# A change to a kernel

A Trainium2 kernel in raw Bass. Each change is traced through the code before it is run; then its result is given, and at the end why.

## The kernel

This version passes the check below. Parts that the changes do not touch are left out, as marked.

~~~python
from contextlib import ExitStack
import concourse.bass as bass
from concourse import mybir
F32 = mybir.dt.float32
U32 = mybir.dt.uint32
F16 = mybir.dt.float16
ALU = mybir.AluOpType
ACT = mybir.ActivationFunctionType
AX = mybir.AxisListType
P = 128
D = 128
HEADS, GROUPS, HD = 16, 4, 8
REP = HEADS // GROUPS
B, S = 4, 1024
TPB = S // P
TILES = B * TPB
WINDOW = 32
CT = 4
CN = CT * P
CHUNKS = TILES // CT
# ... lines 21 to 30 left out
def nth(steps, name):
    return steps.index(name) + 1
LAYERS = 2
SLOT_COLS = 2 * BANK
RING_SLOTS, PROB_SLOTS = 2, 6
# ... lines 36 to 41 left out
QUARTERS = PARTS * PARTS
TURNED = REP + 1
# ... lines 44 to 48 left out
SHARES = 3
FINAL = SHARES - 1
SHARE_CHUNKS = (4, 2, 2)
SHARE_TILES = tuple(CT * n for n in SHARE_CHUNKS)
TILES_SO_FAR = tuple(sum(SHARE_TILES[:n + 1]) for n in range(SHARES))
SHARE_FIRST = (0,) + TILES_SO_FAR[:-1]
POSITIONS = 2 * TILES + EXPERTS
SHARE_ENDS = tuple(2 * tiles - EXPERTS for tiles in TILES_SO_FAR[:-1]) + (POSITIONS,)
SHARE_BEGINS = (0,) + SHARE_ENDS[:-1]
SHARE_POSITIONS = tuple(end - begin for begin, end in zip(SHARE_BEGINS, SHARE_ENDS))
READY_POSITIONS = tuple(SHARE_BEGINS[FINAL] + EXPERTS * (part + 1) for part in range(FINAL)) + (POSITIONS,)
CAPACITY = TILES
X_BLOCKS = EXPERTS * CAPACITY + EXPERTS
LISTS = tuple(EXPERTS * (part + 1) for part in range(SHARES))
LATE = CHUNKS - 2
TO_ROW, FIRST_EXPERT, GAIN_AT, WEIGHT = range(D, D + 4)
ROW = D + 4
SCAN, ENDS = 8, 16
SHIFTS = tuple(tuple(2 ** n for n in range(6) if 2 ** n < tiles) for tiles in SHARE_TILES)
END_SHIFTS = tuple(tuple(2 ** n for n in range(6) if 2 ** n < entries) for entries in LISTS)
ROUTE = [(0, "route_add"), (1, "route_stats"), (2, "route_moments"), (4, "route_power"), (8, "route_token"), (10, "route_turn"), (12, "route_move"), (14, "route_logits"), (15, "route_bias")]
CHOOSE = [(17, "choose_exp"), (18, "choose", "prob"), (19, "choose", "first"), (20, "choose", "second"),
# ... lines 71 to 75 left out
SEND = [(SENDS_FROM + i * 3 // 2, "send", i) for i in range(2 * SHARE_TILES[0])]
INSIDE = [CHOOSE + SEND,
          CHOOSE[:1] + [(17, "choose", "prob"), (17, "choose", "first"), (20, "choose", "second"), (20, "choose", "third"),
# ... lines 79 to 82 left out
P_DVE = [["one_plus", "prob", "top1", "is1", "place1", "first1", "mark", "pick1", "others",
# ... lines 84 to 87 left out
         *(["mid_left", "mid_first", "third_from"] if part == FINAL else []), *(["rest"] if part else []),
         *(["early_over", "early"] if part < FINAL else []),
         *(f"ends{n}" for n in END_SHIFTS[part]), "start", "gap", "jump", "past", "leap", "block", "place", "row",
         "owners", "expert", "weights_at", "table", *(["clipped", "newly"] if part < FINAL else []),
         *(["taken_first", "taken_rest"] if 0 < part < FINAL else [])] for part in range(SHARES)]
# ... lines 93 to 97 left out
PREPARE = [(0, "square"), (2, "sum"), (3, "invert"), (4, "refine"), (5, "scale"), (8, "turn_tokens"),
# ... lines 99 to 117 left out
CONSTANTS = sum(CONSTANT_SIZES)
# ... lines 119 to 121 left out
FILL_PAIRS = [c * CT // 2 + pair for c in FILLED for pair in range(CT // 2)]
# ... lines 123 to 134 left out
        self.engine, self.steps, self.semaphore, self.value = engine, steps, semaphore, value
    def __call__(self, name, instruction, *operands):
        before = self.value(nth(self.steps, name) - 1)
# ... lines 138 to 142 left out
def choice_tiles(sb):
    most, positions, entries = max(SHARE_TILES), max(SHARE_POSITIONS), max(LISTS)
    v = {n: sb(f"route_{n}", [P, most, EXPERTS]) for n in
         ("prob", "is_", "place", "pick1", "others", "pick2", "picks", "slot")}
    v["logits"] = [sb(f"route_logits{part}", [P, SHARE_TILES[part], EXPERTS]) for part in range(SHARES)]
    v.update({n: sb(f"tops_{n}", [P, most]) for n in ("top1", "first", "top2", "total", "slot1", "slot2")})
    v["scan"] = [sb(f"scan{p}", [P, SCAN + most, EXPERTS]) for p in range(2)]
    v["ends"] = [sb(f"ends{p}", [P, ENDS + entries]) for p in range(2)]
    v.update(over=sb("over", [P, EXPERTS, TILES]), base=sb("base", [P, EXPERTS]), avail=sb("avail", [P, EXPERTS]),
             early=[sb(f"early{part}", [P, EXPERTS]) for part in range(FINAL)], early_left=sb("early_left", [P, EXPERTS]), taken=sb("taken", [P, entries + 1]),
# ... lines 153 to 155 left out
def choose(dve, st, v, part, p_dve, ranked, stage):
    step = Steps(dve, P_DVE[part], p_dve, lambda n: n)
    tiles, positions, begin, entries = SHARE_TILES[part], SHARE_POSITIONS[part], SHARE_BEGINS[part], LISTS[part]
    wide = lambda ap: ap.unsqueeze(2).to_broadcast([P, tiles, EXPERTS])
    per_tile = lambda ap: ap[:, 0:EXPERTS].unsqueeze(1).to_broadcast([P, tiles, EXPERTS])
    of_part = slice(SHARE_FIRST[part], SHARE_FIRST[part] + tiles)
# ... lines 162 to 164 left out
    top1, first, top2, total, slot1, slot2 = (
        v[n][:, 0:tiles] for n in ("top1", "first", "top2", "total", "slot1", "slot2"))
    scan, ends, rank = v["scan"], v["ends"], st["rank"]
    scanned = scan[len(SHIFTS[part]) % 2]
    index, marked, table, base = st["index"], st["marked"], st["table"], v["base"]
# ... lines 170 to 172 left out
    whole = int(part < FINAL)
    every = base[:].unsqueeze(2).to_broadcast([P, EXPERTS, begun])
    cum = ends[len(END_SHIFTS[part]) % 2]
    flat = v["past"][:] if part == FINAL else v["over"][:].rearrange("p e m -> p (e m)")
# ... lines 177 to 184 left out
    if stage == "first":
        step("is1", dve.tensor_tensor, is_, prob, wide(top1), ALU.is_equal)
        step("place1", dve.tensor_tensor, place, is_, per_tile(rank), ALU.mult)
        step("first1", dve.tensor_reduce, first, place, AX.X, ALU.max)
        step("mark", dve.tensor_scalar, marked[:, of_part, FIRST_EXPERT], first, -1.0, float(EXPERTS + 1), ALU.mult,
             ALU.add)
        step("pick1", dve.tensor_tensor, pick1, place, wide(first), ALU.is_equal)
# ... lines 192 to 196 left out
    if stage == "third":
        step("first2", dve.tensor_reduce, first, place, AX.X, ALU.max)
        step("pick2", dve.tensor_tensor, pick2, place, wide(first), ALU.is_equal)
# ... lines 200 to 216 left out
    if stage == "slot2":
        step("index1", dve.tensor_copy, index[:, of_part, 0], slot1)
        step("index2", dve.tensor_copy, index[:, of_part, 1], slot2)
    if stage == "blocks":
# ... lines 221 to 223 left out
        if part:
# ... lines 225 to 232 left out
            if part == FINAL:
# ... lines 234 to 239 left out
        if part < FINAL:
# ... lines 241 to 260 left out
    if stage == "experts":
# ... lines 262 to 264 left out
        if part < FINAL:
# ... lines 266 to 273 left out
    if stage == "weights":
        step("total", dve.tensor_tensor, total, top1, top2, ALU.add)
        step("inverse", dve.reciprocal, total, total)
        step("weight2", dve.tensor_tensor, marked[:, of_part, WEIGHT], top2, total, ALU.mult)
        step("gain", dve.tensor_tensor, top1, top1, top2, ALU.subtract)
        step("weight1", dve.tensor_tensor, marked[:, of_part, GAIN_AT], top1, total, ALU.mult)
def slot_order():
# ... lines 281 to 299 left out
    left = B * TPB - sum(len(v) for v in LOCAL_INSIDE.values())
# ... lines 301 to 305 left out
def attention_layers(nc, st):
# ... lines 307 to 313 left out
    for n, (tile, kt, pair, step) in enumerate(order):
        if kt is None:
            weighed_in.append((step + BAND_LAG, 0, n, tile, kt))
        elif pair:
# ... lines 318 to 356 left out
    before = {}
    for q in sorted(range(QTILES), key=first_weighed.get):
        before[q] = next((p for p in sorted(range(QTILES), key=first_weighed.get, reverse=True)
                          if bank_of[p] == bank_of[q] and first_weighed[p] < first_weighed[q]), None)
        assert before[q] is None or added_step[before[q]] <= first_weighed[q], (tiles[q], tiles[before[q]])
        assert q < 2 or added_step[q - 2] <= last_weighed[q]
    chosen_after = {sum(SHARE_CHUNKS[:part + 1]) - 1: part for part in range(FINAL)}
    part_of_chunk = [part for part in range(SHARES) for _ in range(SHARE_CHUNKS[part])]
# ... lines 365 to 375 left out
    def banks_of(starts, route_starts=()):
# ... lines 377 to 380 left out
        for s in sorted(beside):
            for chunk, *stage in beside[s]:
                if stage[0] not in SIDE_MOVES:
                    continue
                bank = free_from.index(min(free_from))
# ... lines 386 to 412 left out
    for first, entries in ((starts[-1], FILL), (slot_step[N - LAST_LOCALS], FILL_END)):
        for when, *stage in entries:
            fills.setdefault(first + when, []).append(stage)
    STEPS_ALL = range(min(beside), max(max(beside), max(fills), added_step[-1]) + 1)
    side_work = {s: sum(SIDE_WORK.get(stage[1], 0) for stage in beside.get(s, [])) + 2 * sum(weighings[w][1] is None for w in weigh_at.get(s, []))
# ... lines 418 to 425 left out
    with ExitStack() as ctx:
        def sb(name, shape, dt=F32):
            return ctx.enter_context(nc.sbuf_tensor(name, shape, dt))
        def ps(name, shape, dt=F32):
            return ctx.enter_context(nc.psum_tensor(name, shape, dt))
        def sem(name):
            return ctx.enter_context(nc.semaphore(name))
# ... lines 433 to 438 left out
        on = sb("on", [P, P // VW, REP, HD])
# ... lines 440 to 445 left out
        def scores_at(n, at_col, width):
            first = n % RING_SLOTS * SLOT_COLS + at_col
            return ps_s[:, first:first + width]
        def probs_at(n, at_col, width):
            first = n % PROB_SLOTS * SLOT_COLS + at_col
            return prob[:, first:first + width]
# ... lines 452 to 470 left out
        pairs = sb("pairs", [P, CT, TURNED, GROUPS, QUARTERS, HD], F16)
# ... lines 472 to 477 left out
        fill_gates, fill_silus, fill_ups, fill_hiddens, fill_downs, fill_moves, fill_adds = (
            sem(n) for n in ("fill_gates", "fill_silus", "fill_ups", "fill_hiddens", "fill_downs", "fill_moves", "fill_adds"))
        by_head = pairs[:].rearrange("p t s g i d -> p (t s g) i d")
        scored, exped, shut, banded, weighed = (sem(n) for n in ("scored", "exped", "shut", "banded", "weighed"))
        sums_turned, inverses, heads_ready, heads_turned, y_ready, added = (
            sem(n) for n in ("sums_turned", "inverses", "heads_ready", "heads_turned", "y_ready", "added"))
        squared, summed, logged, inverted = (sem(n) for n in ("squared", "summed", "logged", "inverted"))
        xn_ready, xt_turned, xt_ready, projected, rope, roped_ready = (
            sem(n) for n in ("xn_ready", "xt_turned", "xt_ready", "projected", "rope", "roped_ready"))
        head_squared, head_logged, head_inverted, norm, split, paired, turned, parts_out = (
            sem(n) for n in ("head_squared", "head_logged", "head_inverted", "norm", "split", "paired",
                             "turned", "parts_out"))
        values_turned, values_out, keys_out = (sem(n) for n in ("values_turned", "values_out", "keys_out"))
        rows_cleared = sem("rows_cleared")
        r_loaded, r_dve, r_powered, r_turned, r_moved, r_logits, route_made = (
            sem(n) for n in ("r_loaded", "r_dve", "r_powered", "r_turned", "r_moved", "r_logits",
                             "route_made"))
        p_dve, p_exped, p_ranked = (st[n] for n in ("p_dve", "p_exped", "p_ranked"))
        R_STEPS = (["sum"] + [f"stats{t}" for t in range(CT)] + [f"moments{t}" for t in range(CT)]
                   + ["var_eps"] + [f"token{t}" for t in range(CT)] + ["logit"])
        TOKEN = f"token{CT - 1}"
        values_zeroed, blocks_zeroed, values_cleared, band_made, cleared = (
            sem(n) for n in ("values_zeroed", "blocks_zeroed", "values_cleared", "band_made", "cleared"))
        def after(engine, semaphore, value):
            if value > 0:
                engine.wait_ge(semaphore, value)
# ... lines 504 to 507 left out
        def turn_value(k, j):
            return TURNS * k + (TURNS - 1, 0, 1).index(j) + 1
# ... lines 510 to 520 left out
        def fill_tokens(n):
            first = FILL_PAIRS[n] * 2 % CT
            return routed_tokens(FILL_PAIRS[n] * 2 // CT)[:, first:first + 2, :]
# ... lines 524 to 531 left out
        def side_ranks(chunk):
            tiles = SHARE_TILES[part_of_chunk[chunk_number[chunk]]]
# ... lines 534 to 555 left out
        def _(sp):
            for b in range(1, B):
                of = slice(b * TPB, (b + 1) * TPB)
                sp.dma_start(x[:, of, :], st["hidden_tiles"][:, of, :]).then_inc(st["x_loaded"][b], 16)
            for name in ("weights", "w_router", "bias", "constants", "ids"):
                source = st["expert_ins"][name]
                sp.dma_start(st[name][:], source if len(source.shape) > 1 else source.partition_broadcast(P)
                             ).then_inc(st["experts_loaded"], 16)
            blank = st["expert_ins"]["blank"].rearrange("(e p) d -> e (p d)", p=P)
            x_blocks = st["x_rows"].rearrange("(n p) d -> n (p d)", p=P)
            for e in range(EXPERTS):
                sp.wait_ge(scored, CLEAR_ROWS_EVERY * (e + 1))
                sp.dma_start(x_blocks[e * CAPACITY:(e + 1) * CAPACITY, :],
                             blank[e:e + 1, :].to_broadcast([CAPACITY, P * ROW])).then_inc(rows_cleared, 16)
            sp.dma_start(x_blocks[EXPERTS * CAPACITY:X_BLOCKS, :], blank[EXPERTS:2 * EXPERTS, :]).then_inc(rows_cleared, 16)
            for k, chunk in enumerate(ROUTED):
                after(sp, r_dve, route_value(k - 1, "sum"))
                sp.dma_start(r_in[:], st["hidden_tiles"][:, tiles_of(chunk), :]).then_inc(r_loaded, 16)
            sp.wait_ge(rows_cleared, 16 * ROWS_CLEARED)
        @block.gpsimd
        def _(pool):
            newest, sent = [], [0] * FINAL
            def issued(semaphore, value):
                newest[:] = [(semaphore, value)]
            def square(chunk, k):
# ... lines 581 to 583 left out
                elif b == 0 and c:
# ... lines 585 to 587 left out
                after(pool, summed, SUM * (k - 1) + 1)
# ... lines 589 to 591 left out
            def scale(chunk, k):
                pool.wait_ge(summed, SUM * (k + 1))
                after(pool, xt_turned, k)
# ... lines 595 to 597 left out
            def add(chunk, k):
                pool.wait_ge(rope, rope_value(k, 1, "sine_odd"))
                after(pool, norm, norm_value(k - 1, "normed"))
                pool.tensor_tensor(roped[:], roped[:], tsin[:], ALU.add).then_inc(roped_ready, 1)
                issued(roped_ready, k + 1)
            def square_heads(chunk, k):
                pool.wait_ge(roped_ready, k + 1)
                after(pool, split, SPLITS * k)
                pool.tensor_tensor(sqh[:], roped[:], roped[:], ALU.mult).then_inc(head_squared, 1)
                issued(head_squared, k + 1)
            def pair_parts(chunk, k):
                pool.wait_ge(split, SPLITS * (k + 1))
                for i in range(PARTS):
                    pool.tensor_copy(pairs[:, :, REP, :, PARTS + i, :], pairs[:, :, REP, :, 1 - i, :]
                                     ).then_inc(paired, 1)
                to_heads = pairs[:, :, 0:REP].rearrange("p t s g i d -> p t (s g) (i d)")
                pool.tensor_copy(to_heads[:, :, :, PARTS * HD:], to_heads[:, :, :, 0:PARTS * HD]).then_inc(paired, 1)
                issued(paired, PAIRINGS * (k + 1))
            def spread_keys(chunk, k):
# ... lines 617 to 621 left out
                for part in range(FINAL):
                    after(pool, st["dispatched"][part], sent[part])
# ... lines 624 to 670 left out
            def make_route():
# ... lines 672 to 679 left out
                pool.tensor_copy(st["marked"][:, :, TO_ROW], st["ids"][:]).then_inc(route_made, 1)
# ... lines 681 to 689 left out
            def send(chunk, k, i):
# ... lines 691 to 696 left out
                t, n = SHARE_FIRST[part] + i // 2, i % 2
                pool.indirect_dma_start(
                    st["x_rows"], bass.IndirectOffsetOnAxis(ap=st["index"][:, t, n:n + 1], axis=0), st["marked"][:, t, :], None
                ).then_inc(st["dispatched"][part], 16)
                sent[part] = 16 * (i + 1)
            def fill_hidden(n):
                pool.wait_ge(fill_silus, n + 1)
                pool.wait_ge(fill_ups, n + 1)
                after(pool, fill_downs, n - FILL_BUFFERS + 1)
# ... lines 706 to 710 left out
            def fill_added(n):
                pool.wait_ge(fill_moves, n + 1)
                if not n:
                    pool.wait_ge(st["dispatched"][0], 16 * 2 * SHARE_TILES[0])
# ... lines 715 to 735 left out
        def _(act):
            def invert(chunk, k):
                act.wait_ge(summed, SUM * k + 2)
                after(act, xn_ready, k)
# ... lines 740 to 765 left out
            def route_move(chunk, k):
# ... lines 767 to 769 left out
                else:
                    after(act, r_logits, k)
# ... lines 772 to 776 left out
            def fill_gated(n):
# ... lines 778 to 780 left out
                after(act, fill_hiddens, n - FILL_BUFFERS + 1)
# ... lines 782 to 793 left out
        def _(dve):
# ... lines 795 to 811 left out
            def move_tokens(chunk, k):
# ... lines 813 to 817 left out
                after(dve, projected, 2 * k)
                dve.tensor_scalar(xt[:], side_tokens(chunk), st["norm_w"][chunk[0]][:], None, ALU.mult
                                  ).then_inc(xt_ready, 1)
            def rotate(chunk, k, h):
# ... lines 822 to 825 left out
                after(dve, norm, norm_value(k - 1, "normed"))
# ... lines 827 to 841 left out
                if layer:
                    after(dve, values_turned, local_number[chunk])
# ... lines 844 to 875 left out
            def split_heads(chunk, k):
                dve.wait_ge(norm, norm_value(k, "normed"))
                after(dve, turned, TURNS * k)
# ... lines 879 to 882 left out
            def move_parts(chunk, k, j):
# ... lines 884 to 887 left out
                if j == TURNS - 1:
                    if layer:
                        after(dve, keys_out, GROUPS * local_number[chunk])
# ... lines 891 to 893 left out
                first = c * CN + j * 2 * P
                dve.tensor_copy(qs[b % QUERY_BATCHES][:, :, first:first + 2 * P], side_parts(chunk, j)).then_inc(parts_out, 1)
            def turn_sums(q):
                dve.wait_ge(weighed, tile_weighed[q])
                after(dve, heads_ready, q)
                dve.transpose(sums[:].rearrange("p r b v -> p (r b v)"), sums_bank(q).rearrange("p r q -> p (r q)")
                              ).then_inc(sums_turned, 1)
            def heads_of(q):
# ... lines 902 to 904 left out
                after(dve, heads_turned, q)
# ... lines 906 to 909 left out
                after(dve, y_ready, q - 1)
# ... lines 911 to 933 left out
            def route_add(chunk, k):
# ... lines 935 to 938 left out
                route_step(k)("sum", dve.tensor_tensor, of, of, r_in[:], ALU.add)
# ... lines 940 to 952 left out
            def route_bias(chunk, k):
# ... lines 954 to 957 left out
                first = k * CT - SHARE_FIRST[part]
                route_step(k)("logit", dve.tensor_tensor, choice["logits"][part][:, first:first + CT, :], side_logits(chunk),
# ... lines 960 to 969 left out
            at_every_step(attend, {"sum": sum_squares, "refine": refine_tokens, "move_tokens": move_tokens,
# ... lines 971 to 975 left out
        def _(pe):
# ... lines 977 to 1008 left out
            def turn_parts(chunk, k, j):
                pe.wait_ge(paired, PAIRINGS * (k + 1))
                take_side(bank_for[chunk, "turn_parts", j], parts_out, turn_value(k, j))
                if j == TURNS - 1:
                    for t in range(CT):
                        last = pe.transpose(side_keys(chunk)[:, t * P:(t + 1) * P],
                                            pairs[:, t, REP].rearrange("p g i d -> p (g i d)"), ident_half[:])
                else:
                    for t in range(2):
                        for r in range(REP):
                            last = pe.transpose(side_parts(chunk, j)[:, r, t * P:(t + 1) * P],
                                                pairs[:, 2 * j + t, r].rearrange("p g i d -> p (g i d)"), ident_half[:])
# ... lines 1021 to 1035 left out
            def choose_rank(chunk, k):
                pe.wait_ge(route_made, ROUTE_MADE)
                part = chosen_after[k]
                picks = choice["picks"][:, 0:SHARE_TILES[part], :]
# ... lines 1040 to 1043 left out
            def score(n, newest):
# ... lines 1045 to 1051 left out
                after(pe, exped, newest - RING_SLOTS + 1)
                if n == N - LAST_LOCALS:
                    pe.wait_ge(fill_ups, FILLS)
                if layer:
                    blocks = key_blocks(qt)
                    for m, (kb, at_query, width, at_col) in enumerate(blocks):
                        first = qt * P + at_query
                        last = pe.matmul(scores_at(n, at_col, REP * width).rearrange("p (r q) -> p r q", r=REP),
                                         kd[b % 2][:, kb, :], qs[b % QUERY_BATCHES][:, :, first:first + width], start=True,
# ... lines 1061 to 1070 left out
            def weigh(w):
# ... lines 1072 to 1076 left out
                elif kt == qt:
# ... lines 1078 to 1082 left out
                    if layer:
                        pe.wait_ge(values_out, GROUPS * (local_number[chunk] + 1))
                    else:
                        pe.wait_ge(rope, rope_value(chunk_number[chunk], 1, "values"))
                if q == QTILES - LAST_LOCALS:
                    pe.wait_ge(fill_moves, FILLS)
                if w == firsts[q] and bank_of[q] >= 2:
                    take_side(bank_of[q] - 2, added, q + 1)
                elif w == firsts[q] and before[q] is not None:
                    pe.wait_ge(added, before[q] + 1)
                if layer:
                    blocks = key_blocks(qt)
                    for m, (kb, at_query, width, at_col) in enumerate(blocks):
                        last = pe.matmul(bank[:, :, at_query:at_query + width], vd[b % 2][:, kb, :],
                                         probs_at(n, at_col, REP * width).rearrange("p (r q) -> p r q", r=REP),
                                         start=m == 0, stop=m == len(blocks) - 1)
                    last.then_inc(weighed, 1)
                    return
                for g in range(GROUPS):
                    last = pe.matmul(bank[g * VW:(g + 1) * VW, :, :], va[b % VALUE_BATCHES][:, kt, g, :],
                                     probs_at(n + g // 2, g % 2 * BANK, BANK).rearrange("p (r q) -> p r q", q=P),
                                     start=w == firsts[q], stop=w == lasts[q])
                last.then_inc(weighed, 1)
            def project_heads(q):
                pe.wait_ge(heads_turned, q + 1)
                pe.matmul(sums_bank(q)[:, 1, :], ot[q % 2][:], st["wo"][tiles[q][0]][:], start=True, stop=True
                          ).then_inc(y_ready, 1)
            def fill_gate(n):
                if not n:
                    pe.wait_ge(exped, N - LAST_LOCALS)
                after(pe, fill_ups, n - RING_SLOTS + 1)
                for f in range(2 * FF // P):
                    last = pe.matmul(fill_scores(n)[:, f * 2 * P:(f + 1) * 2 * P], weights[:, f * P:(f + 1) * P], fill_tokens(n),
                                     start=True, stop=True)
                last.then_inc(fill_gates, 1)
            def fill_down(n):
                pe.wait_ge(fill_hiddens, n + 1)
                if not n:
                    pe.wait_ge(added, QTILES - LAST_LOCALS)
                after(pe, fill_moves, n - 1)
                hidden = fill_hidden_to[n % FILL_BUFFERS].rearrange("p (f t n) -> p f t n", f=2, t=2)
                for t in range(2):
                    for f in range(2):
                        at_col = 2 * FF + f * D
                        last = pe.matmul(fill_sums(n)[:, t, :], hidden[:, f, t, :], weights[:, at_col:at_col + D], start=f == 0,
                                         stop=f == 1)
                last.then_inc(fill_downs, 1)
            def attend(s):
                for n in scores_in.get(s, []):
                    score(n, scores_in[s][-1])
                if s in project_at:
                    project_heads(project_at[s])
                for w in weigh_at.get(s, []):
                    weigh(w)
            at_every_step(attend, {"turn_tokens": turn_tokens, "project": project_tokens, "turn_values": turn_values,
                                   "turn_parts": turn_parts, "route_turn": route_turn, "route_logits": route_logits,
                                   "choose_rank": choose_rank, "fill_gate": fill_gate, "fill_down": fill_down})
PAIRS = POSITIONS // 2
SHARE_PAIRS = tuple(end // 2 for end in SHARE_ENDS)
READY_PAIRS = tuple(end // 2 for end in READY_POSITIONS)
RING = 8
GROUP = 4
SHARED_FIRST = [8, 9, 10, 11]
SHARED_LAST = [12, 13, 14, 15, 4, 5]
SEQUENCE = ([("shared", j) for j in SHARED_FIRST] + [("routed", m) for m in range(PAIRS)] + [("shared", j) for j in SHARED_LAST])
ROUTED_AT = {m: n for n, (kind, m) in enumerate(SEQUENCE) if kind == "routed"}
SHARED_AT = {j: n for n, (kind, j) in enumerate(SEQUENCE) if kind == "shared"}
MARKED_AT = {ROUTED_AT[m] + 2: m // GROUP for m in range(0, PAIRS, GROUP)}
LATE_BEGIN, LATE_AT = 1, 4
PICK_AT = {1: {"blocks": 4, "ends": 4, "starts": 5, "past": 5, "rows": 6, "experts": 6},
           2: {"prob": 8, "first": 8, "second": 9, "third": 9, "weights": 9, "totals": 11, "scan": 11, "slots": 11, "slot1": 12,
               "slot2": 12, "blocks": 13, "ends": 14, "starts": 15, "past": 16, "rows": 17, "experts": 18}}
TURN_AT = {c: SHARED_AT[c * CT // 2] - 3 if c * CT // 2 in SHARED_LAST else SHARED_FIRST.index(c * CT // 2) // 2 - 1
           for c in range(LATE) if c not in FILLED} | {c: LATE_AT + c - LATE for c in range(LATE, CHUNKS)}
LOGITS_AT = LATE_AT + 2
GATHERED_AT = {0: 34, 1: 36, 3: 38, 4: 40, 2: 41, 5: 42, 6: 46, 7: 47}
LAST = 2
IN_TIME = [f for f, when in GATHERED_AT.items() if f not in FILLED and when <= SHARED_AT[2 * f] + LAST]
END_AT = {f: SHARED_AT[2 * f + 1] + LAST if f in IN_TIME else when + 1 for f, when in GATHERED_AT.items()}
END_STEPS = {f: 6 if f in FILLED else 2 for f in END_AT} | {4: 6, 5: 4}
# ... lines 1163 to 1168 stand in the diff
    index, table, x_rows, dispatched = (st[k] for k in ("index", "table", "x_rows", "dispatched"))
    late = slice(LATE * CT, CHUNKS * CT)
    MARKS = ["is_first", "to_row", "gain", "weight"]
    END = (["first", "second"] + [f"{name}{t}" for pair in range(CT // 2) for name in ("stats", "moments")
                                  for t in range(2 * pair, 2 * pair + 2)] + ["var_eps", "shift"])
    LATE_TILES = (CHUNKS - LATE) * CT
    LATE_STEPS = (["sum"] + [f"stats{t}" for t in range(LATE_TILES)] + [f"moments{t}" for t in range(LATE_TILES)]
                  + ["var_eps", "shift", "logit"])
    with ExitStack() as ctx:
        def sb(name, shape, dt=F32):
            return ctx.enter_context(nc.sbuf_tensor(name, shape, dt))
        def ps(name, shape, dt=F32):
            return ctx.enter_context(nc.psum_tensor(name, shape, dt))
        def sem(name):
            return ctx.enter_context(nc.semaphore(name))
        x_in = sb("x_in", [P, LATE_TILES, D])
        choice["past"] = sb("past", [P, SHARE_POSITIONS[FINAL] * LISTS[FINAL]])
        tokens_t = sb("tokens_t", [P, TILES, P])
        acc = sb("acc", [P, TILES, D])
        rows = sb("rows", [P, RING, 2, ROW])
        rows_t = [sb(f"rows_t{p}", [P, 2, P]) for p in range(2)]
        gated = [sb(f"gated{p}", [P, 2, FF]) for p in range(2)]
        hidden = [sb(f"hidden{p}", [P, 2, FF]) for p in range(2)]
        hidden_t = [sb(f"hidden_t{p}", [P, 2, 2, P]) for p in range(2)]
        y = [sb(f"y{m}", [P, 2, D]) for m in range(PAIRS)]
        to_row, of_weight = sb("to_row", [P, PAIRS, 2], U32), sb("of_weight", [P, PAIRS, 2])
        is_first = sb("is_first", [P, GROUP, 2])
        chosen_y = [sb(f"chosen_y{f}", [P, CT, 2, D]) for f in range(CHUNKS)]
        result = [sb(f"result{p}", [P, CT, D]) for p in range(RESULTS)]
        stats = [sb(f"stats{f}", [P, CT, 6]) for f in range(CHUNKS)]
        moments = [sb(f"moments{f}", [P, CT, 2]) for f in range(CHUNKS)]
        rstd, shift = ([sb(f"{n}{f}", [P, CT]) for f in range(CHUNKS)] for n in ("rstd", "shift"))
        l_stats, l_moments = sb("l_stats", [P, LATE_TILES, 6]), sb("l_moments", [P, LATE_TILES, 2])
        l_rstd, l_shift = (sb(n, [P, LATE_TILES]) for n in ("l_rstd", "l_shift"))
        y_rows = nc.dram_tensor("y_rows", [2 * TILES * P + 2 * EXPERTS * P, D], F32).ap()
        ps_gu = [ps(f"ps_gu{p}", [P, 2, 2 * FF]) for p in range(2)]
        ps_h = ps("ps_h", [P, 2, 2, P])
        ps_y = ps("ps_y", [P, 2, D])
        ps_x = ps("ps_x", [P, CT, P])
        ps_r = ps("ps_r", [P, 3, SHARE_TILES[FINAL], EXPERTS])
        x_loaded, l_dve, l_powered, l_tokens, l_logits = (
            sem(n) for n in ("x_loaded", "l_dve", "l_powered", "l_tokens", "l_logits"))
        p_dve, p_exped, p_ranked = (st[n] for n in ("p_dve", "p_exped", "p_ranked"))
        rows_loaded = [sem(f"rows_loaded{p}") for p in range(RING)]
        marks_read = sem("marks_read")
        y_sent = [sem(f"y_sent{group}") for group in range(SHARES)]
        rows_turned, rows_moved, tokens_turned, tokens_moved = (
            sem(n) for n in ("rows_turned", "rows_moved", "tokens_turned", "tokens_moved"))
        gates, silus, hiddens, h_turned, h_moved, downs, y_out = (
            sem(n) for n in ("gates", "silus", "hiddens", "h_turned", "h_moved", "downs", "y_out"))
        chosen = [sem(f"chosen{f}") for f in range(CHUNKS)]
        f_dve = [sem(f"f_dve{f}") for f in range(CHUNKS)]
        f_rstd, f_result, out_stored = sem("f_rstd"), sem("f_result"), [sem(f"out_stored{p}") for p in range(RESULTS)]
        results = sorted(END_AT, key=END_AT.get)
        powers = results
        def after(engine, semaphore, value):
            if value > 0:
                engine.wait_ge(semaphore, value)
        def part_of(m):
            return sum(m >= end for end in SHARE_PAIRS)
        def group_of(m):
            return sum(m >= end for end in READY_PAIRS)
        def chunk(c):
            return slice(c * CT, (c + 1) * CT)
        def routed(n):
            return SEQUENCE[n][0] == "routed"
        def routed_before(n):
            return sum(kind == "routed" for kind, _ in SEQUENCE[:max(n, 0)])
        def gate(n):
            return ps_gu[n % 2][:, :, 0:FF] if routed(n) else ps_gu[n % 2][:, 0].rearrange("p (t f) -> p t f", f=FF)
        def up(n):
            return ps_gu[n % 2][:, :, FF:] if routed(n) else ps_gu[n % 2][:, 1].rearrange("p (t f) -> p t f", f=FF)
        def beside(n):
            return n > ROUTED_AT[PAIRS - 1] and n % 2 == 1
        def y_of(n):
            return ps_h[:].rearrange("p f t n -> p (f t n)")[:, 0:2 * D].rearrange("p (t d) -> p t d", d=D) if beside(n) else ps_y[:]
        def y_before(n):
            return max([k for k in range(n) if beside(k) == beside(n)], default=-1)
        def turned_at(step):
            return [c for c, when in TURN_AT.items() if when == step]
        TURNED = sorted(TURN_AT, key=TURN_AT.get)
        block = ctx.enter_context(nc.Block())
        @block.sync
        def _(sp):
            sp.dma_start(x_in[:], st["hidden_tiles"][:, late, :]).then_inc(x_loaded, 16)
            def load_chosen(part):
                pairs = READY_PAIRS[part] - (READY_PAIRS[part - 1] if part else 0)
                sp.wait_ge(y_sent[part], 16 * 2 * pairs)
                first = SHARE_FIRST[part] // CT
                for f in [f for f in GATHERED_AT if first <= f < first + SHARE_CHUNKS[part]]:
                    of = y_rows[2 * f * CN:2 * (f + 1) * CN, :].rearrange("(t p k) d -> p t k d", p=P, k=2)
                    sp.dma_start(chosen_y[f][:], of).then_inc(chosen[f], 16)
            row_at = [sp.alloc_register(f"row{k}") for k in range(2 * GROUP)]
            for m in range(PAIRS):
                if m % GROUP == 0:
                    after(sp, p_dve[part_of(m)], picked(part_of(m), "row"))
                    sp.load(row_at, st["row_table"][0:1, 2 * m:2 * (m + GROUP)])
                    first_rows = [sp.snap(r, min_val=0, max_val=(X_BLOCKS - 1) * P) for r in row_at]
                if m == 0 or m in SHARE_PAIRS:
                    sp.wait_ge(dispatched[part_of(m)], 16 * 2 * SHARE_TILES[part_of(m)])
                after(sp, rows_turned, m - RING + 1)
                after(sp, marks_read, len(MARKS) * ((m - RING) // GROUP + 1))
                for t in range(2):
                    sp.dma_start(rows[:, m % RING, t, :], x_rows[bass.ds(first_rows[2 * (m % GROUP) + t], P), :]
                                 ).then_inc(rows_loaded[m % RING], 16)
            for part in range(SHARES):
                load_chosen(part)
            for p in range(RESULTS):
                sp.wait_ge(out_stored[p], 16 * CHUNKS // RESULTS)
        @block.gpsimd
        def _(pool):
            def late_power():
                pool.wait_ge(l_dve, nth(LATE_STEPS, "var_eps"))
                pool.tensor_tensor(l_rstd[:], l_rstd[:], st["half"][:], ALU.pow).then_inc(l_powered, 1)
# ... lines 1283 to 1295 stand in the diff
                    ).then_inc(y_sent[group_of(m)], 16)
            def power(f):
                pool.wait_ge(f_dve[f], nth(END, "var_eps"))
                pool.tensor_tensor(rstd[f][:], rstd[f][:], st["half"][:, 0:CT], ALU.pow).then_inc(f_rstd, 1)
            def dispatch_rest():
                for i in range(SENT_INSIDE, 2 * SHARE_TILES[1]):
                    t, k = SHARE_FIRST[1] + i // 2, i % 2
                    pool.indirect_dma_start(
                        x_rows, bass.IndirectOffsetOnAxis(ap=index[:, t, k:k + 1], axis=0), st["marked"][:, t, :], None
                    ).then_inc(dispatched[1], 16)
            dispatch_rest()
            late_power()
            for m in range(PAIRS):
                if m == FINAL_SENDS:
                    dispatch()
                if m in POWER_BEFORE:
                    power(POWER_BEFORE[m])
                send_y(m)
            for f in results:
                if f not in FILLED:
                    power(f)
        @block.scalar
        def _(act):
            def silu(n):
                act.wait_ge(gates, n + 1)
                after(act, hiddens, n - 1)
                act.activation(gated[n % 2][:], gate(n), ACT.Silu).then_inc(silus, 1)
            def move_rows(m):
                act.wait_ge(rows_turned, m + 1)
                after(act, gates, ROUTED_AT[m] - 1)
                act.activation(rows_t[m % 2][:], ps_x[:, 0:2, :], ACT.Copy).then_inc(rows_moved, 1)
            def move_tokens(c):
                act.wait_ge(tokens_turned, TURNED.index(c) + 1)
                act.activation(tokens_t[:, chunk(c), :], ps_x[:], ACT.Copy).then_inc(tokens_moved, 1)
            def move_hidden(n):
                act.wait_ge(h_turned, SEQUENCE[n][1] + 1)
                after(act, downs, n - 1)
                act.activation(hidden_t[n % 2][:], ps_h[:], ACT.Copy).then_inc(h_moved, 1)
            def store_result(f):
                place = results.index(f)
                act.wait_ge(f_result, CT * (place + 1))
                act.dma_start(out.rearrange("b (t p) d -> p (b t) d", p=P)[:, chunk(f), :], result[place % RESULTS][:]
                              ).then_inc(out_stored[place % RESULTS], 16)
            def normed(f):
                place = results.index(f)
                act.wait_ge(f_dve[f], nth(END, "shift"))
                after(act, out_stored[place % RESULTS], 16 * (place // RESULTS))
                for t in range(CT):
                    act.activation(result[place % RESULTS][:, t, :], acc[:, f * CT + t, :], ACT.Identity, bias=shift[f][:, t:t + 1],
                                   scale=rstd[f][:, t:t + 1]).then_inc(f_result, 1)
            def late_tokens():
                act.wait_ge(l_dve, nth(LATE_STEPS, "shift"))
                for t in range(LATE_TILES):
                    of = x[:, LATE * CT + t, :]
                    act.activation(of, of, ACT.Identity, bias=l_shift[:, t:t + 1], scale=l_rstd[:, t:t + 1]).then_inc(l_tokens, 1)
            for c in turned_at(-1):
                move_tokens(c)
            for step in STEPS:
                if step < len(SEQUENCE):
                    silu(step)
                    if step + 1 < len(SEQUENCE) and routed(step + 1):
                        move_rows(SEQUENCE[step + 1][1])
                if 0 <= step - 1 < len(SEQUENCE) and routed(step - 1):
                    move_hidden(step - 1)
                if step == LATE_AT - 1:
                    late_tokens()
                for c in turned_at(step):
                    move_tokens(c)
                if step == LOGITS_AT + 1:
                    act.wait_ge(l_dve, nth(LATE_STEPS, "logit"))
                    act.activation(choice["logits"][FINAL][:], choice["logits"][FINAL][:], ACT.Exp, scale=-1.0).then_inc(p_exped[FINAL], 1)
                for f in [f for f, when in END_AT.items() if when + END_STEPS[f] == step]:
                    normed(f)
                    store_result(f)
        @block.vector
        def _(dve):
            def late_step():
                return Steps(dve, LATE_STEPS, l_dve, lambda n: n)
            def end_step(f):
                return Steps(dve, END, f_dve[f], lambda n: n)
            def end_pair(f, pair):
                step = end_step(f)
                for t in range(2 * pair, 2 * pair + 2):
                    step(f"stats{t}", dve.bn_stats, stats[f][:, t, :], acc[:, f * CT + t, :])
                for t in range(2 * pair, 2 * pair + 2):
                    step(f"moments{t}", dve.bn_aggr, moments[f][:, t, :], stats[f][:, t, :])
            def multiply(n):
                dve.wait_ge(silus, n + 1)
                if routed(n):
                    after(dve, h_turned, routed_before(n - 1))
                    to = hidden[n % 2][:]
                else:
                    after(dve, downs, n - 1)
# ... lines 1389 to 1407 left out
            def read_marks(g):
                pairs = slice(g * GROUP, (g + 1) * GROUP)
# ... lines 1410 to 1412 left out
                if g * GROUP in SHARE_PAIRS:
                    part = part_of(g * GROUP)
# ... lines 1415 to 1418 left out
                step("to_row", dve.scalar_tensor_tensor, to_row[:, pairs, :], is_first[:], -1.0, of[:, :, :, TO_ROW], ALU.mult,
                     ALU.add)
                step("gain", dve.tensor_tensor, is_first[:], is_first[:], of[:, :, :, GAIN_AT], ALU.mult)
                step("weight", dve.tensor_tensor, of_weight[:, pairs, :], is_first[:], of[:, :, :, WEIGHT], ALU.add)
            def combine(f, n):
# ... lines 1424 to 1427 left out
                step("first", dve.tensor_tensor, acc[:, chunk(f), :], (x if f in IN_TIME or f in FILLED else acc)[:, chunk(f), :],
                     chosen_y[f][:, :, 0, :], ALU.add)
                step("second", dve.tensor_tensor, acc[:, chunk(f), :], acc[:, chunk(f), :], chosen_y[f][:, :, 1, :], ALU.add)
            for n in STEPS:
# ... lines 1432 to 1437 left out
                if n == LATE_BEGIN:
                    dve.wait_ge(x_loaded, 16)
                    late_step()("sum", dve.tensor_tensor, x[:, late, :], x[:, late, :], x_in[:], ALU.add)
# ... lines 1441 to 1449 left out
                if n == LOGITS_AT:
                    dve.wait_ge(l_logits, 1)
                    late_step()("logit", dve.tensor_tensor, choice["logits"][FINAL][:], ps_r[:, 0],
# ... lines 1453 to 1466 left out
                for f in [f for f, when in END_AT.items() if when + END_STEPS[f] - 1 == n]:
                    dve.wait_ge(f_rstd, powers.index(f) + 1)
# ... lines 1469 to 1471 left out
        def _(pe):
# ... lines 1473 to 1477 left out
            def load_weights(m):
                if m in SHARE_PAIRS:
                    pe.wait_ge(p_dve[part_of(m)], picked(part_of(m), "table"))
# ... lines 1481 to 1484 left out
            def gate_up(n):
# ... lines 1486 to 1488 left out
                else:
                    pe.wait_ge(tokens_moved, TURNED.index(2 * m // CT) + 1)
                after(pe, hiddens, n - 1)
                if kind == "routed":
                    for t, e in enumerate(weights_at[m]):
                        last = pe.matmul(ps_gu[n % 2][:, t, :], rows_t[m % 2][:, t, :], weights[:, bass.ds(e, 2 * FF)],
# ... lines 1495 to 1500 left out
            def turn_hidden(n):
                pe.wait_ge(hiddens, n + 1)
                after(pe, h_moved, SEQUENCE[n][1])
# ... lines 1504 to 1514 left out
            def turn_tokens(c):
                side_free()
                side_moved["tokens"] = (tokens_moved, TURNED.index(c) + 1)
# ... lines 1518 to 1520 left out
            def down(n):
# ... lines 1522 to 1526 left out
                after(pe, y_out, y_before(n) + 1)
# ... lines 1528 to 1530 left out
                for t in range(2):
                    for f in range(2):
                        at_col = 2 * FF + f * D
                        of = weights[:, bass.ds(weights_at[m][t] + at_col, D)] if kind == "routed" else \
# ... lines 1535 to 1539 left out
            for n in STEPS:
# ... lines 1541 to 1548 left out
                for part in [part for part, at in PICK_AT.items() if at.get("weights", -2) + 1 == n]:
                    pe.wait_ge(p_dve[part], picked(part, "picks"))
                    picks = choice["picks"][:, 0:SHARE_TILES[part], :]
                    pe.matmul(ps_r[:, 1], st["earlier"][:], picks, start=True, stop=True)
                    pe.matmul(ps_r[:, 2], st["ones"][:], picks, start=True, stop=True).then_inc(p_ranked[part], 1)
                if n == LOGITS_AT:
                    pe.wait_ge(tokens_moved, TURNED.index(CHUNKS - 1) + 1)
# ... lines 1556 to 1565 left out
def setup_phase(nc, ins, st):
    with ExitStack() as ctx:
# ... lines 1568 to 1572 left out
        first = [
# ... lines 1574 to 1587 left out
        def _(sp):
            sp.dma_start(st["x"][:, 0:CT, :], st["hidden_tiles"][:, 0:CT, :]).then_inc(st["x_loaded"][0], 16)
            sp.dma_start(down_t[:], ins["g_kv_down_t"]).then_inc(latent_loaded, 16)
            sp.dma_start(up[:], ins["g_kv_up"]).then_inc(latent_loaded, 16)
            sp.dma_start(st["x"][:, CT:TPB, :], st["hidden_tiles"][:, CT:TPB, :]).then_inc(st["x_second"], 16)
            for to, of in second:
                sp.dma_start(to, of).then_inc(st["local_loaded"], 16)
        @block.scalar
        def _(act):
            for to, of in first:
# ... lines 1598 to 1618 left out
def program(nc, ins, out):
    with ExitStack() as ctx:
        def sb(name, shape, dt=F32):
            return ctx.enter_context(nc.sbuf_tensor(name, shape, dt))
        st = {
            "marked": sb("marked", [P, TILES, ROW]),
# ... lines 1625 to 1634 left out
        st.update(
            weights=sb("weights", [P, (1 + EXPERTS) * WEIGHTS]),
            constants=sb("constants", [P, CONSTANTS]),
            **{n: [ctx.enter_context(nc.semaphore(f"{n}{part}")) for part in range(SHARES)] for n in ("p_dve", "p_exped", "p_ranked")},
            expert_ins=ins, global_loaded=ctx.enter_context(nc.semaphore("global_loaded")),
            x_second=ctx.enter_context(nc.semaphore("x_second")), local_loaded=ctx.enter_context(nc.semaphore("local_loaded")), x_loaded=[ctx.enter_context(nc.semaphore(f"x_in_batch{b}")) for b in range(B)],
            choice=choice_tiles(sb), half=sb("half", [P, SHARE_TILES[FINAL]]),
            x=st["marked"][:, :, 0:D], ids=sb("ids", [P, TILES]), index=sb("index", [P, TILES, 2], U32),
            table=sb("table", [P, POSITIONS], U32), row_table=sb("row_table", [P, POSITIONS], U32), earlier=sb("earlier", [P, P]), ones=sb("ones", [P, P]),
            dispatched=[ctx.enter_context(nc.semaphore(f"dispatched{part}")) for part in range(SHARES)],
            x_rows=nc.dram_tensor("x_rows", [X_BLOCKS * P, ROW], F32).ap(),
# ... lines 1646 to 1652 left out
        st.update(rank=views["rank"], numbers=views["numbers"], regions=views["regions"], first_slots=views["first_slots"],
                  origins=[views["origins"], views["origins_twice"], views["origins_thrice"]],
                  multiples=views["multiples"].rearrange("p (e m) -> p e m", e=EXPERTS))
# ... lines 1656 to 1665 left out
def rotary(base):
# ... lines 1667 to 1670 left out
    return np.repeat(cos, 2, axis=1), np.stack([-sin, sin], axis=-1).reshape(S, HD)
def kernel(**inputs):
# ... lines 1673 to 1690 left out
    arrays = {
        "hidden": a["hidden"], "norm1_w": a["norm1_w"], "norm2_w": a["norm2_w"],
        "g_wq": by_turn(a["g_wq"]), "g_kv_down_t": a["g_kv_down"].T,
        "g_kv_up": np.concatenate([a["g_k_up"], a["g_v_up"]], axis=1), "g_wo": a["g_wo"],
        "l_wqkv": np.concatenate([by_turn(a["l_wq"]), a["l_wk"], a["l_wv"]], axis=1), "l_wo": a["l_wo"],
        "cos_g": cos_g, "sin_g": sin_g, "cos_l": cos_l, "sin_l": sin_l,
        "weights": np.concatenate([slices(a["sg_w"], a["wg"]), slices(a["su_w"], a["wu"]),
                                   down.reshape(P, 1 + EXPERTS, -1)], axis=2).reshape(D, -1),
        "constants": constants,
        "w_router": a["router_w"].T, "bias": a["routing_bias"],
        "ids": rows[1:B * S * 2:2].reshape(TILES, P).T, "blank": blank,
# ... lines 1702 to 1709 left out
~~~

## The check

Each version is built for the chip and then run in the instruction-level simulator with its race detector on. The run must end, and the outputs must be finite and agree with the reference within bounds. A version can fail by a data race, a semaphore race, a deadlock, NaN or inf, wrong values, a read of memory that it has not written, or a refusal by the build. The simulator fills memory that was never written with NaN and refuses most reads of bytes that still belong to an earlier tile.

## Change 1, to the kernel above

~~~diff
--- before.py
+++ after.py
@@ -1163,6 +1163,7 @@
 POWER_BEFORE = {END_AT[f] - SHARED_AT[SHARED_FIRST[-1]] - LAST: f for f in FILLED}
 FINAL_SENDS = 6
 RESULTS = 4
+FLYING = 3
 STEPS = range(0, len(SEQUENCE) + 7)
 def expert_phase(nc, ins, out, st):
     x, ident, weights, choice = (st[k] for k in ("x", "ident", "weights", "choice"))
@@ -1283,13 +1284,17 @@
             def dispatch():
                 pool.wait_ge(p_dve[FINAL], picked(FINAL, "index2"))
                 pool.wait_ge(l_tokens, LATE_TILES)
-                for t in range(SHARE_FIRST[FINAL], TILES):
-                    for k in range(2):
-                        pool.indirect_dma_start(
-                            x_rows, bass.IndirectOffsetOnAxis(ap=index[:, t, k:k + 1], axis=0), st["marked"][:, t, :], None
-                        ).then_inc(dispatched[FINAL], 16)
+                for i in range(2 * SHARE_TILES[FINAL]):
+                    t, k = SHARE_FIRST[FINAL] + i // 2, i % 2
+                    after(pool, dispatched[FINAL], 16 * (i - FLYING + 1))
+                    pool.indirect_dma_start(
+                        x_rows, bass.IndirectOffsetOnAxis(ap=index[:, t, k:k + 1], axis=0), st["marked"][:, t, :], None
+                    ).then_inc(dispatched[FINAL], 16)
             def send_y(m):
                 pool.wait_ge(y_out, ROUTED_AT[m] + 1)
+                if m > 1:
+                    first = READY_PAIRS[group_of(m - 2) - 1] if group_of(m - 2) else 0
+                    pool.wait_ge(y_sent[group_of(m - 2)], 32 * (m - 1 - first))
                 for t in range(2):
                     pool.indirect_dma_start(
                         y_rows, bass.IndirectOffsetOnAxis(ap=to_row[:, m, t:t + 1], axis=0), y[m][:, t, :], None
~~~

### Trace

1. The diff, in order.
 - Hunk 1 adds the constant `FLYING = 3`. It touches no memory.
 - Hunk 2a rewrites the loop in `dispatch()` as one index `i`, and adds `after(pool, dispatched[FINAL], 16 * (i - FLYING + 1))` before each indirect DMA from `marked` to `x_rows`.
 - Hunk 2b adds, in `send_y(m)` for `m > 1`, a wait on `y_sent[group_of(m - 2)]` at `32 * (m - 1 - first)`. It comes before the two indirect DMAs from `y[m]` to `y_rows`.
 - No tensor, bank or shape changes.

2. Does the rewritten loop cover the same transfers?
 - `B, S = 4, 1024` gives TPB = 8 and TILES = 32. `SHARE_CHUNKS = (4, 2, 2)` gives SHARE_TILES = (16, 8, 8) and SHARE_FIRST = (0, 16, 24).
 - The old loop took t in 24..31 with k in 0, 1, which is 16 DMAs. The new one has `2 * SHARE_TILES[FINAL]` = 16 trips: i = 0 gives (24, 0), i = 7 gives (27, 1), i = 15 gives (31, 1).
 - Order and operands are the same, and the total on `dispatched[FINAL]` is still 256. The consumer's line `sp.wait_ge(dispatched[part_of(m)], 16 * 2 * SHARE_TILES[part_of(m)])` still asks for 256. Coverage holds.

3. Is the new name legal where it is used? `after` is defined in `expert_phase` before the block and skips values of 0 or less. `FLYING` is at module level. `pool.wait_ge` on a semaphore fed by pool's own DMAs is a form that the attention phase also uses, in `after(pool, st["dispatched"][part], sent[part])`. Nothing here gives the build a reason to refuse.

4. Can the wait in `dispatch()` hang?
 - At i = 0, 1, 2 the values are -32, -16 and 0, so nothing is emitted.
 - At i = 3 the value is 16, with 3 DMAs issued (48 to come).
 - At i = 8 it is 96, with 8 issued (128).
 - At i = 15 it is 208, with 15 issued (240).
 - The value is always at most what was already issued, and a DMA needs nothing later from pool to finish. No deadlock arises here.

5. Can the wait in `send_y` hang, or index the wrong group?
 - `group_of(m)` counts the entries of READY_PAIRS not above m. Its last entry is POSITIONS // 2 = PAIRS, so the result is 0, 1 or 2 for every m in range.
 - `first` is the start of that group. Pairs `first` to m - 2 number m - 1 - first, each adding 32.
 - m = 2: group 0, value 32, pairs 0 and 1 issued (64).
 - m = 3: value 64, issued 96.
 - The line setting EXPERTS is not shown, so the group bounds stay symbolic. With R = READY_PAIRS[0], m = R + 1 looks at pair R - 1 in group 0 and asks for 32 * R, the group's full total. m = R + 2 looks at pair R in group 1 and asks for 32 * (R + 1 - R) = 32, with 64 issued there.
 - At the last, m = PAIRS - 1, the value covers pairs through PAIRS - 3, with PAIRS - 2 issued as well. All values are reachable.

6. Does stalling pool close a cycle with other engines?
 - The new waits depend only on DMAs already issued, whose sources are finished data: `y[m]` behind `y_out`, and `marked` behind `index2` and `l_tokens`. The transfers wait for no other engine, so each stall ends.
 - `power` and `dispatch` come later than before but remain reachable. This closes for hangs.

7. Which increments can satisfy each new wait?
 - The first one executed is in `send_y(2)`, since `dispatch()` runs only at `m == FINAL_SENDS`, which is 6.
 - Pair 0 issued two DMAs, each `.then_inc(y_sent[group_of(m)], 16)`, and so did pair 1, on the same semaphore `y_sent[0]`. Between `send_y(0)` and `send_y(1)` there is only `y_out`, which concerns the producing compute and not the DMAs. `POWER_BEFORE` may insert a `power`, which waits on `f_dve` and not on `y_sent`.
 - Four DMAs can therefore be in flight when pool asks `y_sent[0] >= 32`.

8. Does queue order make 32 mean that pair 0 has landed?
 - The Trainium skill's DMA page says that a DMA's 16 increments come from up to 16 SDMA engines that finish independently. Where two DMAs in flight share a semaphore, a wait for the earlier one's count can pass on early completions of the later one. It asks for one semaphore per in-flight slot.
 - The same page says that issue on one queue or engine does not order DMAs across engines.
 - So 32 can be made of both DMAs of pair 0, or of parts of pair 0 and pair 1. Different increments can meet this wait.

9. The same question for `dispatch()`. At i = 3 the wait is `dispatched[FINAL] >= 16`, with DMAs 0, 1 and 2 all issued and none waited for. Any one of them, or a mix of their engine increments, reaches 16. At i = 8 the value 96 faces 128 issued, so again the identity of the finished six is open. Three in flight on one semaphore with an intermediate threshold recurs on each trip to i = 15.

10. Is the ambiguity harmless for data?
 - The sources `y[m]` are one tensor per pair and are never overwritten in the printed lines. `x_rows` is read after the full 256, and `y_rows` after the full `16 * 2 * pairs`. No buffer reuse depends on the partial values, so wrong values or a data race do not follow.
 - The check, however, names a semaphore race as a failure of its own, independent of what the wait protects.

11. Do other printed waits on DMA semaphores have this form?
 - `rows_cleared` is waited at `16 * ROWS_CLEARED`, `y_sent[part]` and `dispatched[part]` at full counts, and `after(pool, st["dispatched"][part], sent[part])` at everything issued so far.
 - `rows_loaded` has one semaphore per ring slot, `chosen` one per chunk, and `out_stored` one per result slot. `x_second` is split from `x_loaded[0]`.
 - `r_loaded` grows by serial DMAs, each held by `route_value(k - 1, "sum")`.
 - The printed kernel thus keeps each threshold unambiguous, and the two new waits are the first that do not.

12. Weighing. Coverage, group arithmetic, reachability and data ordering close. What stays open is the threshold below the issued total on a shared DMA semaphore, met first at `send_y(2)` and again in `dispatch()` from i = 3. It exists on every schedule that lets the later DMAs be in flight, and no wait excludes that. The forecast is that the race detector reports a semaphore race. The remaining doubt is whether it treats DMAs on one pool queue as completing in order.

Verdict before the run: it fails with a semaphore race (chance of passing: 14 in 100).

### Result

The version failed with a semaphore race.

~~~text
SemaphoreRace: Pool (I-7878) waits for semaphore $189 y_sent0 >= 32, which can be met by Pool (I-7864) (incremented it to 16), Pool (I-7867) (incremented it to 32) and also by Pool (I-7871) (incremented it to 48), Pool (I-7874) (incremented it to 64): on hardware the wait may pass after either.
~~~

## Trying a fix

Steps 7 to 9 found it: the wait for 32 on `y_sent0` is `send_y(2)`'s; I-7864 and I-7867 are pair 0, I-7871 and I-7874 pair 1. Every wait, including `dispatch()`'s, must count everything issued, so batches drain before the next starts and both limits stand.

~~~diff
--- before.py
+++ after.py
@@ -1287,5 +1287,6 @@
                 for i in range(2 * SHARE_TILES[FINAL]):
                     t, k = SHARE_FIRST[FINAL] + i // 2, i % 2
-                    after(pool, dispatched[FINAL], 16 * (i - FLYING + 1))
+                    if i % FLYING == 0:
+                        after(pool, dispatched[FINAL], 16 * i)
                     pool.indirect_dma_start(
                         x_rows, bass.IndirectOffsetOnAxis(ap=index[:, t, k:k + 1], axis=0), st["marked"][:, t, :], None
@@ -1293,7 +1294,8 @@
             def send_y(m):
                 pool.wait_ge(y_out, ROUTED_AT[m] + 1)
-                if m > 1:
-                    first = READY_PAIRS[group_of(m - 2) - 1] if group_of(m - 2) else 0
-                    pool.wait_ge(y_sent[group_of(m - 2)], 32 * (m - 1 - first))
+                if m and m % 2 == 0:
+                    group = group_of(m - 1)
+                    first = READY_PAIRS[group - 1] if group else 0
+                    pool.wait_ge(y_sent[group], 32 * (m - first))
                 for t in range(2):
                     pool.indirect_dma_start(
~~~

`send_y(2)` asks for 64 with 64 issued, and `dispatch()` at i = 3 asks for 48 with 48 issued. Later increments come after the wait, so none can stand in. At m = 24 the value is 768, the whole of group 0, since `EXPERTS` cancels in `READY_PAIRS[0]`. No semaphore or memory is added and the final totals stay. The remaining risk is a fault elsewhere that this message hid; it looks small. Chance of passing: 93 in 100.

The patched version passed the check.

The pass confirms that both waits are now unambiguous (simulator only, not run on a chip). It cures the race with more order than needed: each batch drains before the next starts, giving up the overlap between batches. "Every wait ... must count everything issued" is too strong: a lower count is safe where the uncounted increments are ordered after the counted ones, and a semaphore per in-flight slot would also do. That the two-pair limit holds past `READY_PAIRS[1]` rests on `EXPERTS`, a left-out line.

## Why change 1 failed

By the Trainium skill's DMA page, DMAs in flight on one semaphore can fill each other's count, and one queue does not order their completion. Before the change the readers waited only for full totals, which nothing else could fill.

On a chip the wait could really pass early. It only throttles: each `y[m]` is its own tensor and the readers still wait for totals, so by the code the data would not be harmed (not run).

The trace in hindsight. Steps 7 and 8 decided it, and both hold. The message settles the doubt left in step 12: for this wait the checker does not take DMAs of one Pool queue as completing in order. Step 9's fault in `dispatch()` has the same form, but no message names it; the patched version mends it together with `send_y`, so no run tested that hunk alone. Step 5 leaves every group bound symbolic, though the printed lines give `READY_PAIRS[0]` as 24. Step 11 rests partly on left-out lines, such as the value of `ROWS_CLEARED` and the waits on `r_loaded`. Step 10's finding that the data stays ordered fits the code, but no run of the failing version shows it.

To carry over. When a wait is added to limit how many DMAs are in flight, compare its value with everything already issued on that semaphore. If the value is below that total and nothing orders the uncounted increments after the counted ones, either wait for the whole total, in batches, or give each in-flight slot its own semaphore, even if all the DMAs come from one queue.
